# A change to a kernel

A Trainium2 kernel in Tile for eight cores. Each change is traced through the code before it is run; then its result is given, and at the end why.

## The inputs

From the reference program:

~~~python
kernel_name = 'mk_seq_preln_d1_jaxref_r8_4159b4'
~~~

The reference program's inputs, by name, type and shape, before any split over the cores:

~~~text
L0_attn_x: bfloat16 [8, 256, 256]
L0_attn_log_decay: bfloat16 [16]
L0_attn_Wq: bfloat16 [256, 256]
L0_attn_Wk: bfloat16 [256, 256]
L0_attn_Wv: bfloat16 [256, 256]
L0_attn_Wo: bfloat16 [256, 256]
L0_attn_Wg1: bfloat16 [256, 16]
L0_attn_Wg2: bfloat16 [16, 256]
L0_attn_norm_w: bfloat16 [256]
L0_ffn_router_w: bfloat16 [256, 8]
L0_ffn_gate_w: bfloat16 [8, 256, 512]
L0_ffn_up_w: bfloat16 [8, 256, 512]
L0_ffn_down_w: bfloat16 [8, 512, 256]
~~~

## The kernel

This version passes the check below.

~~~python
import concourse.bass as bass
from concourse import mybir
from concourse.libnrt import PhysicalAddress, get_dma_mask_from_physical, logical_to_physical_core_id
BF = mybir.dt.bfloat16
F32 = mybir.dt.float32
F16 = mybir.dt.float16
I32 = mybir.dt.int32
AF = mybir.ActivationFunctionType
ALU = mybir.AluOpType
AX = mybir.AxisListType
EPS = 1e-5
BIG = 16384.0
GROUP = [list(range(8))]
def input_shard_spec():
    return {"L0_attn_x": (("core_a", "core_b", "hbm"), None, None)}
def kernel(tc, ins, outs):
    nc = tc.nc
    V, S, G, T = nc.vector, nc.scalar, nc.gpsimd, nc.tensor
    out = outs[0]
    i = {k[3:]: v for k, v in ins.items()}
    with tc.sbuf_pool(name="sb", bufs=1) as sb, tc.psum_pool(name="ps", bufs=8) as pp, tc.manual_schedule():
        def st(shape, dt, name):
            return sb.tile(shape, dt, name=name)
        reuse = {F32: [], BF: []}
        def pt(dt=F32):
            if reuse[dt]:
                reuse[dt].append(reuse[dt].pop(0))
                return reuse[dt][-1]
            return pp.tile([128, 512 if dt == F32 else 1024], dt, name="ps", tag="ps")
        x = st([128, 2, 256], BF, "x")
        nc.sync.dma_start(out=x[:], in_=i["attn_x"][0].rearrange("(a p) d -> p a d", p=128))
        ldb = st([128, 16], BF, "ldb")
        nc.scalar.dma_start(out=ldb[:], in_=i["attn_log_decay"][:][None, :].broadcast_to([128, 16]))
        def wload(eng, name, cols):
            t = st([128, 2, cols], BF, "w_" + name)
            eng.dma_start(out=t[:], in_=i[name].rearrange("(k p) e -> p k e", p=128))
            return t
        wq = wload(nc.sync, "attn_Wq", 256)
        wk = wload(nc.sync, "attn_Wk", 256)
        wv = st([128, 2, 272], BF, "wv")
        nc.sync.dma_start(out=wv[:, :, 0:256], in_=i["attn_Wv"].rearrange("(k p) e -> p k e", p=128))
        nc.sync.dma_start(out=wv[:, :, 256:272], in_=i["attn_Wg1"].rearrange("(k p) e -> p k e", p=128))
        wg2 = st([48, 256], BF, "wg2")
        g1s = st([48, 256], BF, "g1s")
        G.memset(wg2[:], 0.0)
        G.memset(g1s[:], 0.0)
        for r in (0, 32):
            nc.sync.dma_start(out=wg2[r : r + 16, :], in_=i["attn_Wg2"][:, :])
        wo = wload(nc.sync, "attn_Wo", 256)
        rw = wload(nc.sync, "ffn_router_w", 8)
        nw16 = st([128, 2], BF, "nw16")
        nc.sync.dma_start(out=nw16[:], in_=i["attn_norm_w"].rearrange("(a p) -> p a", a=2))
        gw = st([128, 8, 2, 512], BF, "gw")
        uw = st([128, 8, 2, 512], BF, "uw")
        dw = st([128, 8, 4, 256], BF, "dw")
        for e in range(8):
            nc.sync.dma_start(out=gw[:, e], in_=i["ffn_gate_w"][e].rearrange("(k p) f -> p k f", p=128))
            nc.sync.dma_start(out=uw[:, e], in_=i["ffn_up_w"][e].rearrange("(k p) f -> p k f", p=128))
            nc.sync.dma_start(out=dw[:, e], in_=i["ffn_down_w"][e].rearrange("(k p) f -> p k f", p=128))
        small = dict(allow_small_or_imprecise_dtypes=True)
        onesb = st([128, 512], BF, "onesb")
        V.memset(onesb[:], 1.0)
        scr = st([128, 2], F32, "scr")
        V.memset(scr[:], 0.0)
        def table(func):
            S.activation(scr[:, 1:2], scr[:, 0:1], func)
        def warm(n, cols=512):
            p = pt()
            for _ in range(n):
                T.matmul(p[:, 0:cols], lhsT=onesb[:, 0:128], rhs=onesb[:, 0:cols], start=True, stop=True)
        table(AF.Exp)
        warm(3)
        onesf = st([128, 128], F32, "onesf")
        V.memset(onesf[:], 1.0)
        meanw = st([128, 128], BF, "meanw")
        V.memset(meanw[:], 1.0 / 256.0)
        blk = st([128, 8, 16], F32, "blk")
        V.memset(blk[:], 1.0)
        mhalf = st([128, 2], F32, "mhalf")
        V.memset(mhalf[:], -0.5)
        idb = st([128, 128], BF, "idb")
        G.affine_select(out=idb[:], in_=onesb[:, 0:128], pattern=[[-1, 128]], compare_op=ALU.is_equal, fill=0.0, base=0, channel_multiplier=1)
        dif = st([128, 32], F32, "dif")
        G.iota(dif[:], pattern=[[4, 32]], base=0, channel_multiplier=-1, **small)
        V.tensor_scalar(dif[:], dif[:], -3.0, None, ALU.max)
        c03 = st([128, 4], F32, "c03")
        G.iota(c03[:], pattern=[[1, 4]], base=0, channel_multiplier=0, **small)
        c41 = st([128, 32], F32, "c41")
        G.iota(c41[:], pattern=[[4, 32]], base=1, channel_multiplier=0, **small)
        for c, b in ((1, 0), (-1, 15)):
            G.affine_select(out=blk[:], in_=blk[:], pattern=[[-16 * c, 8], [0, 16]], compare_op=ALU.is_ge, fill=0.0, base=b, channel_multiplier=c)
        idf = st([128, 128], F32, "idf")
        ktz = st([128, 2, 8, 32], F32, "ktz")
        G.memset(ktz[:].rearrange("p a b c -> p (a b c)"), 0.0)
        G.affine_select(out=idf[:], in_=onesf[:], pattern=[[-1, 128]], compare_op=ALU.is_equal, fill=0.0, base=0, channel_multiplier=1)
        vz = st([128, 2, 2, 8, 32], F32, "vz")
        V.memset(vz[:].rearrange("p a b c d -> p (a b c d)"), 0.0)
        xt = st([128, 2, 256], BF, "xt")
        pxt = pt(BF)
        for k in range(2):
            for t in range(2):
                T.transpose(pxt[:, 256 * k + 128 * t : 256 * k + 128 * t + 128], x[:, t, 128 * k : 128 * k + 128], idb[:])
        S.copy(xt[:].rearrange("p a b -> p (a b)"), pxt[:, 0:512])
        def ln_var(srcs, nm):
            mv = st([128, 2, 2], F32, "mv" + nm)
            bs = [st([128, 6], F32, f"bs{nm}{t}") for t in range(2)]
            for t in range(2):
                V.bn_stats(bs[t][:], srcs[t])
            for t in range(2):
                V.bn_aggr(mv[:, t], bs[t][:])
            return mv
        mv1 = ln_var([x[:, 0], x[:, 1]], "1")
        rstd = st([128, 2], F32, "rstd")
        V.tensor_scalar(rstd[:], mv1[:, :, 1], EPS, None, ALU.add)
        ee = st([128, 648], F32, "ee")
        dpa = [ee[:, 0:256].rearrange("p (a b) -> p a b", a=8), ee[:, 320:576].rearrange("p (a b) -> p a b", a=8)]
        dqa = ee[:, 256:320].rearrange("p (a b) -> p a b", a=16)
        qa = ee[:, 576:640].rearrange("p (a b) -> p a b", a=2)
        qb = ee[:, 640:648].rearrange("p (a b) -> p a b", a=2)
        def outer(eng, dst, l, r):
            n, m = dst.shape[1], dst.shape[2]
            eng.tensor_tensor(dst, l.unsqueeze(2).broadcast_to([128, n, m]), r.unsqueeze(1).broadcast_to([128, n, m]), ALU.mult)
        ldm = st([128, 2, 8], F32, "ldm")
        ldc = st([128, 2], F32, "ldc")
        outer(G, dpa[0], ldb[:, 0:8], dif[:])
        G.tensor_tensor(ldm[:], ldb[:].rearrange("p (a b) -> p a b", a=2), blk[:, :, 0].unsqueeze(1).broadcast_to([128, 2, 8]), ALU.mult)
        outer(G, dqa, ldb[:], c03[:])
        G.tensor_tensor(rstd[:], rstd[:], mhalf[:], ALU.pow)
        S.activation(ee[:, 0:320], ee[:, 0:320], AF.Exp)
        outer(V, dpa[1], ldb[:, 8:16], dif[:])
        V.tensor_reduce(ldc[:], ldm[:], AX.X, ALU.add)
        outer(V, qa, ldc[:], c41[:])
        outer(V, qb, ldc[:], c03[:])
        S.activation(ee[:, 320:648], ee[:, 320:648], AF.Exp)
        warm(1)
        pmean = pt()
        for k in range(2):
            T.matmul(pmean[:, 0:256], lhsT=meanw[:], rhs=xt[:, k, :], start=(k == 0), stop=(k == 1))
        xc = st([128, 2, 256], F32, "xc")
        xhi = st([128, 2, 256], BF, "xhi")
        xlo = st([128, 2, 256], BF, "xlo")
        for k in range(2):
            V.tensor_tensor(xc[:, k], xt[:, k], pmean[:, 0:256], ALU.subtract)
            S.copy(xhi[:, k], xc[:, k])
        for k in range(2):
            V.tensor_tensor(xlo[:, k], xc[:, k], xhi[:, k], ALU.subtract)
        table(AF.Silu)
        warm(2)
        pR = pt()
        rb = st([128, 256], F32, "rb")
        for t in range(2):
            T.matmul(pR[:, 128 * t : 128 * t + 128], lhsT=rstd[:, t : t + 1].broadcast_to([128, 128]), rhs=idf[:], start=True, stop=True)
        V.tensor_copy(rb[:], pR[:, 0:256])
        par = st([128, 2], F32, "par")
        V.tensor_reduce(par[:, 0:1], blk[:, 0::2, 0:1].rearrange("p a b -> p (a b)"), AX.X, ALU.add)
        V.tensor_reduce(par[:, 1:2], blk[:, 1::2, 0:1].rearrange("p a b -> p (a b)"), AX.X, ALU.add)
        pq = [pt(), pt()]
        pk = [pt(), pt()]
        def proj_qk(h):
            n = 0
            for k in range(2):
                for xx in (xhi, xlo):
                    for dst, w in ((pq[h], wq), (pk[h], wk)):
                        T.matmul(dst[:, 0:256], lhsT=w[:, k, 128 * h : 128 * h + 128], rhs=xx[:, k, :], start=(n == 0), stop=(n == 3))
                    n += 1
        def proj_tok(dst, w, t):
            n = 0
            for k in range(2):
                for xx in (xhi, xlo):
                    T.matmul(dst, lhsT=xx[:, k, 128 * t : 128 * t + 128], rhs=w[:, k, :], start=(n == 0), stop=(n == 3))
                    n += 1
        proj_qk(0)
        proj_qk(1)
        qT = st([128, 2, 256], F32, "qT")
        ks = st([128, 2, 256], F32, "ks")
        kTm = [st([128, 2, 256], F32, f"kT{j}") for j in range(2)]
        def scale_qk(h):
            V.tensor_tensor(qT[:, h], pq[h][:, 0:256], rb[:], ALU.mult)
            V.tensor_tensor(ks[:, h], pk[h][:, 0:256], rb[:], ALU.mult)
        def silu_qk(h):
            S.activation(qT[:, h], qT[:, h], AF.Silu)
            for j in range(2):
                S.activation(kTm[j][:, h], ks[:, h], AF.Silu, scale=par[:, j : j + 1])
        dm = st([128, 16, 128], F32, "dm")
        def dm_mul(eng, g):
            eng.tensor_tensor(
                dm[:, 2 * g : 2 * g + 2].rearrange("p h (a b) -> p h a b", b=4),
                dpa[g // 4][:, 2 * (g % 4) : 2 * (g % 4) + 2].unsqueeze(3).broadcast_to([128, 2, 32, 4]),
                dqa[:, 2 * g : 2 * g + 2].unsqueeze(2).broadcast_to([128, 2, 32, 4]),
                ALU.mult,
            )
        def dm_sel(g):
            G.affine_select(out=dm[:, 2 * g : 2 * g + 2], in_=dm[:, 2 * g : 2 * g + 2], pattern=[[0, 2], [1, 128]], compare_op=ALU.is_ge, fill=0.0, base=0, channel_multiplier=-1)
        for g in range(4):
            dm_mul(G, g)
            dm_sel(g)
        scale_qk(0)
        silu_qk(0)
        scale_qk(1)
        silu_qk(1)
        for g in range(4, 8):
            dm_mul(V, g)
            dm_sel(g)
        pv = [pt(), pt()]
        proj_tok(pv[0][:, 0:272], wv, 0)
        scd = st([128, 16, 2, 128], F32, "scd")
        sc = {}
        def scores(h):
            sc[h] = [pt() for _ in range(4)]
            for j in range(2):
                for t in range(2):
                    for g in range(4):
                        T.matmul(
                            sc[h][g][:, 256 * j + 128 * t : 256 * j + 128 * t + 128],
                            lhsT=kTm[j][32 * g : 32 * g + 32, h, 128 * t : 128 * t + 128],
                            rhs=qT[32 * g : 32 * g + 32, h, 128 * t : 128 * t + 128],
                            start=True, stop=True, tile_position=(32 * g, 0),
                        )
        def decay(h, g, how):
            hd = 8 * h + 2 * g
            dmb = dm[:, hd : hd + 2].unsqueeze(2).broadcast_to([128, 2, 2, 128])
            s4 = sc[h][g][:].rearrange("p (j a b) -> p j a b", j=2, a=2)
            if how == "copy":
                S.copy(scd[:, hd : hd + 2], s4)
            elif how == "pool":
                G.tensor_tensor(scd[:, hd : hd + 2], scd[:, hd : hd + 2], dmb, ALU.mult)
            else:
                V.tensor_tensor(scd[:, hd : hd + 2], s4, dmb, ALU.mult)
        rx = st([128, 2, 272], BF, "rx")
        ro = st([128, 2, 264], F32, "ro")
        woT = st([128, 2, 256], BF, "woT")
        rcf = st([128, 2, 8], F32, "rcf")
        rm = st([128, 8], F32, "rm")
        blks = st([128, 8], F32, "blks")
        nwh = st([128, 2], F32, "nwh")
        og = st([128, 2, 256], F32, "og")
        sq = st([128, 2, 256], F32, "sq")
        on = st([128, 2, 256], F32, "on")
        rr = st([128, 2, 16], F32, "rr")
        rre = st([128, 2, 16, 16], F32, "rre")
        po = {}
        def o_T(h, *tt):
            if 0 in tt:
                po[h] = pt()
            for t in tt:
                if t == 1:
                    for g in range(4):
                        gs = slice(32 * g, 32 * g + 32)
                        T.matmul(po[h][gs, 128:256], lhsT=smk[gs, 32 * h : 32 * h + 32], rhs=qdT[gs, h], start=True, stop=False, tile_position=(32 * g, 32 * g), skip_group_check=True)
                for j in range(2):
                    for g in range(4):
                        T.matmul(
                            po[h][32 * g : 32 * g + 32, 128 * t : 128 * t + 128],
                            lhsT=vz[:, t, j, 4 * h + g, :],
                            rhs=scd[:, 8 * h + 2 * g + j, t],
                            start=(t == 0 and j == 0), stop=(j == 1), tile_position=(0, 32 * g), skip_group_check=True,
                        )
        def gate_o(h):
            V.scalar_tensor_tensor(og[:, h], th[:, 256 * h : 256 * h + 256], 1.0, po[h][:, 0:256], ALU.add, ALU.mult)
            S.activation(sq[:, h], og[:, h], AF.Square)
        def project(t, h):
            ts = slice(128 * t, 128 * t + 128)
            T.matmul(px[t][:, 0:264], lhsT=on[:, h, ts], rhs=ro[:, h, :], start=False, stop=(h == 1))
        scores(0)
        decay(0, 3, "copy")
        proj_tok(pv[1][:, 0:272], wv, 1)
        pkt = pt()
        proj_tok(pkt[:, 0:256], wk, 0)
        pr = pt()
        for k in range(2):
            T.matmul(pr[:, 0:8], lhsT=onesb[:, 0:128], rhs=rw[:, k, :], start=(k == 0), stop=(k == 1))
        decay(0, 0, "dve")
        g1 = st([128, 2, 16], F32, "g1")
        ktok = st([128, 16, 16], F32, "ktok")
        def silu_v(t):
            vv = pv[t][:, 0:256].rearrange("p (a j c) -> p j a c", a=8, j=2)
            for j in range(2):
                S.activation(vz[:, t, j, :, 16 * j : 16 * j + 16], vv[:, j], AF.Silu, scale=rstd[:, t : t + 1])
            S.activation(g1[:, t], pv[t][:, 256:272], AF.Copy, scale=rstd[:, t : t + 1])
        silu_v(0)
        S.activation(ktok[:], pkt[:, 0:256].rearrange("p (a b) -> p a b", a=16), AF.Silu, scale=rstd[:, 0:1])
        S.activation(rm[:], pr[:, 0:8], AF.Copy, scale=1.0 / 256.0)
        silu_v(1)
        decay(0, 1, "dve")
        decay(0, 2, "dve")
        decay(0, 3, "pool")
        scores(1)
        for j in range(2):
            V.tensor_tensor(ktz[:, j, :, 16 * j : 16 * j + 16], ktok[:, j::2, :], dm[:, j::2, 127:128].broadcast_to([128, 8, 16]), ALU.mult)
        qd = st([128, 2, 128], F32, "qd")
        G.tensor_tensor(
            qd[:].rearrange("p h (a b) -> p h a b", b=4), qa.unsqueeze(3).broadcast_to([128, 2, 32, 4]), qb.unsqueeze(2).broadcast_to([128, 2, 32, 4]), ALU.mult
        )
        pg1 = pt()
        for t in range(2):
            T.transpose(pg1[0:16, 128 * t : 128 * t + 128], g1[:, t], idf[:])
        S.copy(g1s[0:16], pg1[0:16, 0:256])
        decay(1, 3, "copy")
        decay(1, 0, "dve")
        V.tensor_tensor(g1s[32:48], pg1[0:16, 0:256], g1s[0:16], ALU.subtract)
        pkv = pt()
        for h in range(2):
            for g in range(4):
                for j in range(2):
                    T.matmul(
                        pkv[32 * g : 32 * g + 32, 32 * h : 32 * h + 32], lhsT=ktz[:, j, 4 * h + g, :], rhs=vz[:, 0, j, 4 * h + g, :],
                        start=(j == 0), stop=(j == 1), tile_position=(0, 32 * g), skip_group_check=True,
                    )
        smk = st([128, 64], F32, "smk")
        S.copy(smk[:], pkv[:, 0:64])
        o_T(0, 0)
        pg = pt()
        th = st([128, 512], F32, "th")
        for h in range(2):
            T.matmul(pg[:, 256 * h : 256 * h + 256], lhsT=wg2[:, 128 * h : 128 * h + 128], rhs=g1s[:], start=True, stop=True)
        S.activation(th[:], pg[:], AF.Tanh, scale=0.5)
        table(AF.Sqrt)
        qdT = st([128, 2, 128], F32, "qdT")
        V.tensor_tensor(qdT[:], qT[:, :, 128:256], qd[:], ALU.mult)
        decay(1, 3, "pool")
        decay(1, 1, "dve")
        decay(1, 2, "dve")
        G.memset(rx[:, 0, 128:256], 0.0)
        G.memset(rx[:, 1, 0:128], 0.0)
        G.tensor_copy(rx[:, 0, 0:128], idb[:])
        G.tensor_copy(rx[:, 1, 128:256], idb[:])
        G.tensor_tensor(rcf[:], rw[:], rm[:].unsqueeze(1).broadcast_to([128, 2, 8]), ALU.subtract)
        G.tensor_copy(rx[:, :, 256:264], rcf[:])
        G.tensor_tensor(rx[:, :, 264:272], rcf[:], rx[:, :, 256:264], ALU.subtract)
        G.tensor_copy(ro[:, :, 0:256], wo[:])
        o_T(0, 1)
        pw = pt(BF)
        for e in range(2):
            for d in range(2):
                T.transpose(pw[:, 256 * e + 128 * d : 256 * e + 128 * d + 128], wo[:, d, 128 * e : 128 * e + 128], idb[:])
        gate_o(0)
        V.tensor_copy(woT[:].rearrange("p a b -> p (a b)"), pw[:, 0:512])
        V.tensor_scalar(blks[:], blk[:, :, 0], 1.0 / 64.0, None, ALU.mult)
        V.tensor_scalar(nwh[:], nw16[:], 0.5, None, ALU.mult)
        o_T(1, 0, 1)
        gate_o(1)
        w8 = st([128, 8], F32, "w8")
        G.iota(w8[:], pattern=[[-1, 8]], base=8, channel_multiplier=0, **small)
        ut = st([128, 128], BF, "ut")
        G.affine_select(out=ut[:], in_=onesb[:, 0:128], pattern=[[1, 128]], compare_op=ALU.is_gt, fill=0.0, base=0, channel_multiplier=-1)
        eb = st([128, 8], BF, "eb")
        G.iota(eb[:], pattern=[[256, 8]], base=0, channel_multiplier=0, **small)
        G.affine_select(out=eb[:], in_=eb[:], pattern=[[0, 8]], compare_op=ALU.is_equal, fill=0.0, base=0, channel_multiplier=1)
        iov = st([128, 8, 64], F16, "iov")
        G.iota(iov[:], pattern=[[256, 8], [1, 64]], base=0, channel_multiplier=0, **small)
        thr = st([128, 8, 3], F32, "thr")
        G.iota(thr[:], pattern=[[0, 8], [64, 3]], base=64, channel_multiplier=0, **small)
        ovv = st([128, 8, 3], F32, "ovv")
        G.iota(ovv[:], pattern=[[256, 8], [64, 3]], base=64 - int(BIG), channel_multiplier=0, **small)
        ove = st([128, 8, 3], F32, "ove")
        G.iota(ove[:], pattern=[[1, 8], [0, 3]], base=0, channel_multiplier=0, **small)
        one24 = st([128, 24], F32, "one24")
        G.memset(one24[:], 1.0)
        pms = {}
        prb = {}
        def rms_sum(h):
            pms[h] = pt()
            for t in range(2):
                T.matmul(pms[h][:, 8 * t : 8 * t + 8], lhsT=sq[:, h, 128 * t : 128 * t + 128], rhs=blks[:], start=True, stop=True)
        def rms_root(h):
            V.tensor_scalar(rr[:, h], pms[h][:, 0:16], EPS, None, ALU.add)
            V.reciprocal(rr[:, h], rr[:, h])
            S.activation(rre[:, h], rr[:, h].unsqueeze(2).broadcast_to([128, 16, 16]), AF.Sqrt)
        def spread(h):
            prb[h] = pt()
            for t in range(2):
                T.transpose(prb[h][:, 128 * t : 128 * t + 128], rre[:, h, 8 * t : 8 * t + 8].rearrange("p a b -> p (a b)"), idf[:])
        def norm_o(h):
            V.scalar_tensor_tensor(on[:, h], og[:, h], nwh[:, h : h + 1], prb[h][:, 0:256], ALU.mult, ALU.mult)
        rms_sum(0)
        pwr = pt()
        for d in range(2):
            n = 0
            for e in range(2):
                for j in range(2):
                    T.matmul(pwr[:, 8 * d : 8 * d + 8], lhsT=woT[:, e, 128 * d : 128 * d + 128], rhs=rx[:, e, 256 + 8 * j : 264 + 8 * j], start=(n == 0), stop=(n == 3))
                    n += 1
        V.tensor_copy(ro[:, :, 256:264], pwr[:, 0:16].rearrange("p (d e) -> p d e", d=2))
        rms_root(0)
        px = [pt(), pt()]
        def residual(t):
            ts = slice(128 * t, 128 * t + 128)
            for k in range(2):
                T.matmul(px[t][:, 0:264], lhsT=xt[:, k, ts], rhs=rx[:, k, 0:264], start=(k == 0), stop=False)
                T.matmul(px[t][:, 256:264], lhsT=xt[:, k, ts], rhs=rx[:, k, 264:272], start=False, stop=(k == 1), skip_group_check=True)
        rms_sum(1)
        rms_root(1)
        table(AF.Silu)
        residual(0)
        spread(0)
        norm_o(0)
        residual(1)
        spread(1)
        norm_o(1)
        warm(2, 256)
        project(0, 0)
        project(0, 1)
        project(1, 0)
        project(1, 1)
        mv2 = st([128, 2, 2], F32, "mv2")
        bs2 = [st([128, 6], F32, f"bs2{t}") for t in range(2)]
        z = st([128, 2, 8], F32, "z")
        zz = st([128, 2, 8], F32, "zz")
        mz = st([128, 2], F32, "mz")
        ss = st([128, 2], F32, "ss")
        rstd2 = st([128, 2], F32, "rstd2")
        V.tensor_copy(z[:, 0], px[0][:, 256:264])
        V.bn_stats(bs2[0][:], px[0][:, 0:256])
        V.bn_stats(bs2[1][:], px[1][:, 0:256])
        V.bn_aggr(mv2[:, 0], bs2[0][:])
        V.tensor_copy(z[:, 1], px[1][:, 256:264])
        V.bn_aggr(mv2[:, 1], bs2[1][:])
        V.scalar_tensor_tensor(zz[:], z[:], -1.0, z[:], ALU.mult, ALU.max)
        V.tensor_tensor(zz[:], zz[:], z[:], ALU.mult)
        V.tensor_scalar(rstd2[:], mv2[:, :, 1], EPS, None, ALU.add)
        V.tensor_reduce(mz[:], zz[:], AX.X, ALU.max)
        V.tensor_scalar(ss[:], rstd2[:], 306.25, None, ALU.mult)
        G.tensor_tensor(rstd2[:], rstd2[:], mhalf[:], ALU.pow)
        warm(8, 256)
        V.tensor_tensor(mz[:], mz[:], ss[:], ALU.min)
        t8 = st([128, 2, 8], F32, "t8")
        wm = st([128, 2], F32, "wm")
        oh = st([128, 2, 8], BF, "oh")
        for t in range(2):
            V.scalar_tensor_tensor(t8[:, t], zz[:, t], mz[:, t : t + 1], w8[:], ALU.is_ge, ALU.mult)
        V.tensor_reduce(wm[:], t8[:], AX.X, ALU.max)
        nb2 = st([128, 2], F32, "nb2")
        for t in range(2):
            V.tensor_scalar(oh[:, t], w8[:], wm[:, t : t + 1], None, ALU.is_equal)
        V.scalar_tensor_tensor(nb2[:], mv2[:, :, 0], -1.0, rstd2[:], ALU.mult, ALU.mult)
        hb = st([128, 2, 256], BF, "hb")
        x1 = st([128, 2, 256], F32, "x1")
        for t in range(2):
            S.activation(hb[:, t], px[t][:, 0:256], AF.Identity, scale=rstd2[:, t : t + 1], bias=nb2[:, t : t + 1])
        pc = pt()
        for t in range(2):
            c = pc[:, 8 * t : 8 * t + 8]
            T.matmul(c, lhsT=onesb[:, 0:128], rhs=eb[:], start=True, stop=False)
            if t == 1:
                T.matmul(c, lhsT=onesb[:, 0:128], rhs=oh[:, 0], start=False, stop=False)
            T.matmul(c, lhsT=ut[:], rhs=oh[:, t], start=False, stop=True)
        for t in range(2):
            T.matmul(pc[:, 16:24], lhsT=onesb[:, 0:128], rhs=oh[:, t], start=(t == 0), stop=(t == 1))
        warm(4, 256)
        sl = st([128, 2], F32, "sl")
        tr = st([128, 2, 8], F32, "tr")
        for t in range(2):
            V.scalar_tensor_tensor(tr[:, t], pc[:, 8 * t : 8 * t + 8], 0.0, oh[:, t], ALU.add, ALU.mult, accum_out=sl[:, t : t + 1])
        pm = st([128, 2, 704], BF, "pm")
        for c in range(2):
            for t in range(2):
                V.tensor_scalar(pm[:, t, 256 * c : 256 * c + 256], iov[:, 4 * c : 4 * c + 4].rearrange("p a b -> p (a b)"), sl[:, t : t + 1], None, ALU.is_equal)
        fl = st([128, 24], F32, "fl")
        V.tensor_tensor(fl[:].rearrange("p (e r) -> p e r", r=3), pc[:, 16:24].unsqueeze(2).broadcast_to([128, 8, 3]), thr[:], ALU.is_gt)
        xs = st([128, 2, 704], BF, "xs")
        def dispatch(c0, c1):
            w = c1 - c0
            p = pt()
            for d in range(2):
                for t in range(2):
                    T.matmul(p[:, 256 * d : 256 * d + w], lhsT=hb[:, t, 128 * d : 128 * d + 128], rhs=pm[:, t, c0:c1], start=(t == 0), stop=(t == 1))
            S.copy(xs[:, 0, c0:c1], p[:, 0:w])
            V.tensor_copy(xs[:, 1, c0:c1], p[:, 256 : 256 + w])
        pmT = st([128, 7, 256], BF, "pmT")
        page = [(128 * k, 128) for k in range(4)] + [(512 + 64 * c, 64) for c in range(3)]
        def transposes(ks):
            p = pt(BF)
            for q, k in enumerate(ks):
                s0, w = page[k]
                for t in range(2):
                    T.transpose(p[0:w, 256 * q + 128 * t : 256 * q + 128 * t + 128], pm[:, t, s0 : s0 + w], idb[:])
            return p, ks
        def keep(p, ks):
            w = page[ks[0]][1]
            V.tensor_copy(pmT[0:w, ks[0] : ks[-1] + 1].rearrange("p a b -> p (a b)"), p[0:w, 0 : 256 * len(ks)])
        ob = st([128, 3], F32, "ob")
        oe = st([128, 3], F32, "oe")
        oei = st([128, 4], I32, "oei")
        t24 = st([128, 6, 24], F32, "t24")
        rk = st([128, 24], F32, "rk")
        gk = st([128, 24], F32, "gk")
        so = st([128, 2, 3], F32, "so")
        def find(c):
            V.scalar_tensor_tensor(t24[:, 3 + c], gk[:], float(c + 1), ove[:].rearrange("p e r -> p (e r)"), ALU.is_equal, ALU.mult, accum_out=oe[:, c : c + 1])
            V.scalar_tensor_tensor(t24[:, c], gk[:], float(c + 1), ovv[:].rearrange("p e r -> p (e r)"), ALU.is_equal, ALU.mult, accum_out=ob[:, c : c + 1])
        def place(c):
            for t in range(2):
                V.tensor_scalar(so[:, t, c : c + 1], ob[:, c : c + 1], -1.0, sl[:, t : t + 1], ALU.mult, ALU.add)
            V.tensor_scalar(so[:, :, c], so[:, :, c], -BIG, None, ALU.add)
            for t in range(2):
                V.tensor_scalar(pm[:, t, 512 + 64 * c : 576 + 64 * c], iov[:, 0, :], so[:, t, c : c + 1], None, ALU.is_equal)
        dispatch(0, 256)
        V.tensor_tensor_scan(rk[:], one24[:], fl[:], 0.0, ALU.mult, ALU.add)
        dispatch(256, 512)
        V.tensor_tensor(gk[:], rk[:], fl[:], ALU.mult)
        find(0)
        V.tensor_copy(oei[:, 0:1], oe[:, 0:1])
        V.tensor_copy(oei[:, 3:4], rk[:, 23:24])
        pT = transposes([0, 1, 2, 3])
        er = nc.sync.value_load(oei[0:1, 0:1], min_val=0, max_val=7)
        gwo = st([128, 2, 512], BF, "gwo")
        uwo = st([128, 2, 512], BF, "uwo")
        dwo = st([128, 4, 256], BF, "dwo")
        for dst, w in ((gwo, gw), (uwo, uw), (dwo, dw)):
            nc.sync.dma_start(out=dst[:].rearrange("p a b -> p (a b)"), in_=w[:, bass.ds(er, 1)].rearrange("p e a b -> p (e a b)"))
        ys = st([128, 7, 256], BF, "ys")
        def wsel(w, wo_, e):
            return w[:, e] if isinstance(e, int) else wo_[:] if e is None else w[:, bass.ds(e, 1)].rearrange("p e a b -> p (e a) b")
        def gate_up(k, experts):
            pgt = pt()
            pup = pt()
            for dst, w, wo_ in ((pgt, gw, gwo), (pup, uw, uwo)):
                for j, e in enumerate(experts):
                    for m in range(4):
                        for kk in range(2):
                            T.matmul(dst[:, 256 * j + 64 * m : 256 * j + 64 * m + 64], lhsT=wsel(w, wo_, e)[:, kk, 128 * m : 128 * m + 128], rhs=xs[:, kk, page[k][0] + 64 * j : page[k][0] + 64 * j + 64], start=(kk == 0), stop=(kk == 1))
            return pgt, pup
        def act_gate(pgu, n):
            sg = sb.tile([128, 512], BF, name="sg", tag="sg", bufs=3)
            S.activation(sg[:, 0:n], pgu[0][:, 0:n], AF.Silu)
            return sg
        def mul_up(pgu, sg, n):
            hh = sb.tile([128, 512], BF, name="hh", tag="hh", bufs=3)
            V.tensor_tensor(hh[:, 0:n], pgu[1][:, 0:n], sg[:, 0:n], ALU.mult)
            return hh
        def down(k, experts, hh):
            py = pt()
            for m in range(4):
                for j, e in enumerate(experts):
                    T.matmul(py[64 * j : 64 * j + 64, 0:256], lhsT=hh[:, 256 * j + 64 * m : 256 * j + 64 * m + 64], rhs=wsel(dw, dwo, e)[:, m, :], start=(m == 0), stop=(m == 3), tile_position=(0, 64 * j), skip_group_check=True)
            w = 64 * len(experts)
            S.copy(ys[0:w, k], py[0:w, 0:256])
        chunks = [[2 * k, 2 * k + 1] for k in range(4)] + [[None]]
        gu, sg, hh = {}, {}, {}
        def up(k):
            gu[k] = gate_up(k, chunks[k])
            sg[k] = act_gate(gu[k], 256 * len(chunks[k]))
        def mul(k):
            hh[k] = mul_up(gu[k], sg[k], 256 * len(chunks[k]))
        pf = []
        def combine(k):
            w = page[k][1]
            if not pf:
                pf.extend([pt(), pt()])
            for t in range(2):
                T.matmul(pf[t][:, 0:256], lhsT=pmT[0:w, k, 128 * t : 128 * t + 128], rhs=ys[0:w, k], start=(k == 0), stop=(k == 4))
        pb = st([128, 2], F32, "pb")
        up(0)
        up(1)
        for t in range(2):
            S.copy(x1[:, t], px[t][:, 0:256])
        mul(0)
        keep(*pT)
        place(0)
        down(0, chunks[0], hh[0])
        mul(1)
        up(2)
        dispatch(512, 576)
        pT = transposes([4])
        keep(*pT)
        V.tensor_reduce(pb[:], z[:], AX.X, ALU.max)
        V.tensor_tensor(pb[:], pb[:], rstd2[:], ALU.mult)
        V.tensor_scalar(pb[:], pb[:], 17.5, None, ALU.min)
        down(1, chunks[1], hh[1])
        S.activation(pb[:], pb[:], AF.Tanh, scale=0.5)
        up(3)
        mul(2)
        V.tensor_scalar(pb[:], pb[:], 0.5, 0.5, ALU.mult, ALU.add)
        down(2, chunks[2], hh[2])
        up(4)
        mul(3)
        combine(0)
        combine(1)
        down(3, chunks[3], hh[3])
        mul(4)
        combine(2)
        down(4, chunks[4], hh[4])
        combine(3)
        combine(4)
        many = nc.values_load(oei[0:1, 3:4], engines=(mybir.EngineType.PE, mybir.EngineType.Activation, mybir.EngineType.DVE), min_val=0, max_val=3)
        with tc.If(many > 1):
            reuse[F32], reuse[BF] = [pt() for _ in range(4)], [pt(BF)]
            for c in (1, 2):
                find(c)
                V.tensor_copy(oei[:, c : c + 1], oe[:, c : c + 1])
                place(c)
            for c in (1, 2):
                dispatch(512 + 64 * c, 576 + 64 * c)
                keep(*transposes([4 + c]))
                e1 = nc.tensor.value_load(oei[0:1, c : c + 1], min_val=0, max_val=7)
                p2 = gate_up(4 + c, [e1])
                h2 = mul_up(p2, act_gate(p2, 256), 256)
                down(4 + c, [e1], h2)
            for t in range(2):
                p = pt()
                for c in (1, 2):
                    T.matmul(p[:, 0:256], lhsT=pmT[0:64, 4 + c, 128 * t : 128 * t + 128], rhs=ys[0:64, 4 + c], start=(c == 1), stop=(c == 2))
                V.scalar_tensor_tensor(x1[:, t], p[:, 0:256], pb[:, t : t + 1], x1[:, t], ALU.mult, ALU.add)
        ob_t = [st([128, 256], BF, f"ob_t{t}") for t in range(2)]
        every = [st([128, 8, 256], BF, f"every{t}") for t in range(2)]
        for t in range(2):
            V.scalar_tensor_tensor(ob_t[t][:], pf[t][:, 0:256], pb[:, t : t + 1], x1[:, t], ALU.mult, ALU.add)
        with tc.collective(replica_groups=GROUP, shared_outs=[every[0][:], every[1][:]], sems=2) as cc:
            recv = cc.sems
            for arm in tc.SwitchCoreId([mybir.EngineType.Pool, mybir.EngineType.SP, mybir.EngineType.Activation]):
                rank = arm.logical % 8
                root = logical_to_physical_core_id(arm.logical - rank, arm.node_id_4, trn_type="TRN2")
                dst = PhysicalAddress.from_phys(root, node_id=arm.node_id_4)
                for t in range(2):
                    cc.remote_dma(
                        every[t][:, rank], ob_t[t][:], remote_sem=recv[t], pid=dst.pnc, routing_id=dst.rid,
                        dma_engine_mask=get_dma_mask_from_physical(arm.pa.phys, root),
                    )
                if rank == 0:
                    chip = [logical_to_physical_core_id(arm.logical + r, arm.node_id_4, trn_type="TRN2") for r in range(8)]
                    total = sum(bin(get_dma_mask_from_physical(c, root)).count("1") for c in chip)
                    for t in range(2):
                        cc.wait_inc(recv[t], total, acquire=[every[t][:]])
                    for t in range(2):
                        (nc.sync if t == 0 else nc.scalar).dma_start(out=out.rearrange("r (a p) d -> p a r d", p=128)[:, t], in_=every[t][:])
~~~

## The check

Each version is built for the chip and then run in the instruction-level simulator with its race detector on. The run must end, and the outputs must be finite and agree with the reference within bounds. A version can fail by a data race, a semaphore race, a deadlock, NaN or inf, wrong values, a read of memory that it has not written, or a refusal by the build. The simulator fills memory that was never written with NaN and refuses most reads of bytes that still belong to an earlier tile. Tile gives a tile its slot at its first write; tiles of one tag take their slots in the order in which the code first writes them, while other ready work may be reordered; a deadlock over slots is found when the kernel is built.

## Change 1, to the kernel above

~~~diff
--- before.py
+++ after.py
@@ -80,18 +80,21 @@
         V.memset(mhalf[:], -0.5)
         idb = st([128, 128], BF, "idb")
         G.affine_select(out=idb[:], in_=onesb[:, 0:128], pattern=[[-1, 128]], compare_op=ALU.is_equal, fill=0.0, base=0, channel_multiplier=1)
-        dif = st([128, 32], F32, "dif")
-        G.iota(dif[:], pattern=[[4, 32]], base=0, channel_multiplier=-1, **small)
+        dif = st([128, 16], F32, "dif")
+        for c in (0, 64):
+            G.iota(dif[c : c + 64], pattern=[[4, 16]], base=0, channel_multiplier=-1, **small)
         V.tensor_scalar(dif[:], dif[:], -3.0, None, ALU.max)
         c03 = st([128, 4], F32, "c03")
+        c14 = st([128, 4], F32, "c14")
+        G.iota(c14[:], pattern=[[1, 4]], base=1, channel_multiplier=0, **small)
         G.iota(c03[:], pattern=[[1, 4]], base=0, channel_multiplier=0, **small)
-        c41 = st([128, 32], F32, "c41")
-        G.iota(c41[:], pattern=[[4, 32]], base=1, channel_multiplier=0, **small)
+        c4 = st([128, 17], F32, "c4")
+        G.iota(c4[:], pattern=[[4, 17]], base=0, channel_multiplier=0, **small)
         for c, b in ((1, 0), (-1, 15)):
             G.affine_select(out=blk[:], in_=blk[:], pattern=[[-16 * c, 8], [0, 16]], compare_op=ALU.is_ge, fill=0.0, base=b, channel_multiplier=c)
         idf = st([128, 128], F32, "idf")
-        ktz = st([128, 2, 8, 32], F32, "ktz")
-        G.memset(ktz[:].rearrange("p a b c -> p (a b c)"), 0.0)
+        ktz = st([128, 2, 2, 8, 32], F32, "ktz")
+        G.memset(ktz[:].rearrange("p t a b c -> p (t a b c)"), 0.0)
         G.affine_select(out=idf[:], in_=onesf[:], pattern=[[-1, 128]], compare_op=ALU.is_equal, fill=0.0, base=0, channel_multiplier=1)
         vz = st([128, 2, 2, 8, 32], F32, "vz")
         V.memset(vz[:].rearrange("p a b c d -> p (a b c d)"), 0.0)
@@ -112,11 +115,11 @@
         mv1 = ln_var([x[:, 0], x[:, 1]], "1")
         rstd = st([128, 2], F32, "rstd")
         V.tensor_scalar(rstd[:], mv1[:, :, 1], EPS, None, ALU.add)
-        ee = st([128, 648], F32, "ee")
-        dpa = [ee[:, 0:256].rearrange("p (a b) -> p a b", a=8), ee[:, 320:576].rearrange("p (a b) -> p a b", a=8)]
-        dqa = ee[:, 256:320].rearrange("p (a b) -> p a b", a=16)
-        qa = ee[:, 576:640].rearrange("p (a b) -> p a b", a=2)
-        qb = ee[:, 640:648].rearrange("p (a b) -> p a b", a=2)
+        ee = st([128, 362], F32, "ee")
+        dpa = [ee[:, 0:128].rearrange("p (a b) -> p a b", a=8), ee[:, 192:320].rearrange("p (a b) -> p a b", a=8)]
+        dqa = ee[:, 128:192].rearrange("p (a b) -> p a b", a=16)
+        qa = ee[:, 320:354].rearrange("p (a b) -> p a b", a=2)
+        qb = ee[:, 354:362].rearrange("p (a b) -> p a b", a=2)
         def outer(eng, dst, l, r):
             n, m = dst.shape[1], dst.shape[2]
             eng.tensor_tensor(dst, l.unsqueeze(2).broadcast_to([128, n, m]), r.unsqueeze(1).broadcast_to([128, n, m]), ALU.mult)
@@ -126,12 +129,12 @@
         G.tensor_tensor(ldm[:], ldb[:].rearrange("p (a b) -> p a b", a=2), blk[:, :, 0].unsqueeze(1).broadcast_to([128, 2, 8]), ALU.mult)
         outer(G, dqa, ldb[:], c03[:])
         G.tensor_tensor(rstd[:], rstd[:], mhalf[:], ALU.pow)
-        S.activation(ee[:, 0:320], ee[:, 0:320], AF.Exp)
+        S.activation(ee[:, 0:192], ee[:, 0:192], AF.Exp)
         outer(V, dpa[1], ldb[:, 8:16], dif[:])
         V.tensor_reduce(ldc[:], ldm[:], AX.X, ALU.add)
-        outer(V, qa, ldc[:], c41[:])
-        outer(V, qb, ldc[:], c03[:])
-        S.activation(ee[:, 320:648], ee[:, 320:648], AF.Exp)
+        outer(V, qa, ldc[:], c4[:])
+        outer(V, qb, ldc[:], c14[:])
+        S.activation(ee[:, 192:362], ee[:, 192:362], AF.Exp)
         warm(1)
         pmean = pt()
         for k in range(2):
@@ -181,51 +184,50 @@
             S.activation(qT[:, h], qT[:, h], AF.Silu)
             for j in range(2):
                 S.activation(kTm[j][:, h], ks[:, h], AF.Silu, scale=par[:, j : j + 1])
-        dm = st([128, 16, 128], F32, "dm")
+        dm = st([128, 16, 64], F32, "dm")
         def dm_mul(eng, g):
             eng.tensor_tensor(
-                dm[:, 2 * g : 2 * g + 2].rearrange("p h (a b) -> p h a b", b=4),
-                dpa[g // 4][:, 2 * (g % 4) : 2 * (g % 4) + 2].unsqueeze(3).broadcast_to([128, 2, 32, 4]),
-                dqa[:, 2 * g : 2 * g + 2].unsqueeze(2).broadcast_to([128, 2, 32, 4]),
+                dm[:, 4 * g : 4 * g + 4].rearrange("p h (a b) -> p h a b", b=4),
+                dpa[g // 2][:, 4 * (g % 2) : 4 * (g % 2) + 4].unsqueeze(3).broadcast_to([128, 4, 16, 4]),
+                dqa[:, 4 * g : 4 * g + 4].unsqueeze(2).broadcast_to([128, 4, 16, 4]),
                 ALU.mult,
             )
         def dm_sel(g):
-            G.affine_select(out=dm[:, 2 * g : 2 * g + 2], in_=dm[:, 2 * g : 2 * g + 2], pattern=[[0, 2], [1, 128]], compare_op=ALU.is_ge, fill=0.0, base=0, channel_multiplier=-1)
-        for g in range(4):
+            for c in (0, 64):
+                d = dm[c : c + 64, 4 * g : 4 * g + 4]
+                G.affine_select(out=d, in_=d, pattern=[[0, 4], [1, 64]], compare_op=ALU.is_ge, fill=0.0, base=0, channel_multiplier=-1)
+        for g in range(2):
             dm_mul(G, g)
             dm_sel(g)
         scale_qk(0)
         silu_qk(0)
         scale_qk(1)
         silu_qk(1)
-        for g in range(4, 8):
+        for g in range(2, 4):
             dm_mul(V, g)
             dm_sel(g)
         pv = [pt(), pt()]
         proj_tok(pv[0][:, 0:272], wv, 0)
-        scd = st([128, 16, 2, 128], F32, "scd")
+        scd = st([128, 16, 2, 64], F32, "scd")
         sc = {}
         def scores(h):
             sc[h] = [pt() for _ in range(4)]
             for j in range(2):
                 for t in range(2):
-                    for g in range(4):
-                        T.matmul(
-                            sc[h][g][:, 256 * j + 128 * t : 256 * j + 128 * t + 128],
-                            lhsT=kTm[j][32 * g : 32 * g + 32, h, 128 * t : 128 * t + 128],
-                            rhs=qT[32 * g : 32 * g + 32, h, 128 * t : 128 * t + 128],
-                            start=True, stop=True, tile_position=(32 * g, 0),
-                        )
-        def decay(h, g, how):
+                    for c in range(2):
+                        tok = slice(128 * t + 64 * c, 128 * t + 64 * c + 64)
+                        for g in range(4):
+                            T.matmul(
+                                sc[h][g][64 * c : 64 * c + 64, 128 * j + 64 * t : 128 * j + 64 * t + 64],
+                                lhsT=kTm[j][32 * g : 32 * g + 32, h, tok], rhs=qT[32 * g : 32 * g + 32, h, tok],
+                                start=True, stop=True, tile_position=(32 * g, 64 * c),
+                            )
+        def decay(h, g):
             hd = 8 * h + 2 * g
-            dmb = dm[:, hd : hd + 2].unsqueeze(2).broadcast_to([128, 2, 2, 128])
-            s4 = sc[h][g][:].rearrange("p (j a b) -> p j a b", j=2, a=2)
-            if how == "copy":
-                S.copy(scd[:, hd : hd + 2], s4)
-            elif how == "pool":
-                G.tensor_tensor(scd[:, hd : hd + 2], scd[:, hd : hd + 2], dmb, ALU.mult)
-            else:
-                V.tensor_tensor(scd[:, hd : hd + 2], s4, dmb, ALU.mult)
+            V.tensor_tensor(
+                scd[:, hd : hd + 2], sc[h][g][:, 0:256].rearrange("p (j t b) -> p j t b", j=2, t=2),
+                dm[:, hd : hd + 2].unsqueeze(2).broadcast_to([128, 2, 2, 64]), ALU.mult,
+            )
         rx = st([128, 2, 272], BF, "rx")
         ro = st([128, 2, 264], F32, "ro")
         woT = st([128, 2, 256], BF, "woT")
@@ -239,22 +241,21 @@
         rr = st([128, 2, 16], F32, "rr")
         rre = st([128, 2, 16, 16], F32, "rre")
         po = {}
-        def o_T(h, *tt):
-            if 0 in tt:
-                po[h] = pt()
-            for t in tt:
-                if t == 1:
-                    for g in range(4):
-                        gs = slice(32 * g, 32 * g + 32)
-                        T.matmul(po[h][gs, 128:256], lhsT=smk[gs, 32 * h : 32 * h + 32], rhs=qdT[gs, h], start=True, stop=False, tile_position=(32 * g, 32 * g), skip_group_check=True)
+        def o_T(h):
+            po[h] = pt()
+            for b in range(4):
+                t, c = b // 2, b % 2
+                cols = slice(64 * b, 64 * b + 64)
                 for j in range(2):
                     for g in range(4):
                         T.matmul(
-                            po[h][32 * g : 32 * g + 32, 128 * t : 128 * t + 128],
-                            lhsT=vz[:, t, j, 4 * h + g, :],
-                            rhs=scd[:, 8 * h + 2 * g + j, t],
-                            start=(t == 0 and j == 0), stop=(j == 1), tile_position=(0, 32 * g), skip_group_check=True,
+                            po[h][32 * g : 32 * g + 32, cols], lhsT=vz[64 * c : 64 * c + 64, t, j, 4 * h + g, :], rhs=scd[64 * c : 64 * c + 64, 8 * h + 2 * g + j, t],
+                            start=(b == 0 and j == 0), stop=(b == 0 and j == 1), tile_position=(64 * c, 32 * g), skip_group_check=True,
                         )
+                for g in range(4):
+                    gs = slice(32 * g, 32 * g + 32)
+                    if b:
+                        T.matmul(po[h][gs, cols], lhsT=smk[gs, b - 1, 32 * h : 32 * h + 32], rhs=qdT[gs, h, 64 * b - 64 : 64 * b], start=False, stop=True, tile_position=(32 * g, 32 * g), skip_group_check=True)
         def gate_o(h):
             V.scalar_tensor_tensor(og[:, h], th[:, 256 * h : 256 * h + 256], 1.0, po[h][:, 0:256], ALU.add, ALU.mult)
             S.activation(sq[:, h], og[:, h], AF.Square)
@@ -262,64 +263,76 @@
             ts = slice(128 * t, 128 * t + 128)
             T.matmul(px[t][:, 0:264], lhsT=on[:, h, ts], rhs=ro[:, h, :], start=False, stop=(h == 1))
         scores(0)
-        decay(0, 3, "copy")
         proj_tok(pv[1][:, 0:272], wv, 1)
         pkt = pt()
         proj_tok(pkt[:, 0:256], wk, 0)
+        n = 0
+        for k in range(2):
+            for xx in (xhi, xlo):
+                T.matmul(pkt[0:64, 256:512], lhsT=xx[:, k, 128:192], rhs=wk[:, k, :], start=(n == 0), stop=(n == 3))
+                n += 1
         pr = pt()
         for k in range(2):
             T.matmul(pr[:, 0:8], lhsT=onesb[:, 0:128], rhs=rw[:, k, :], start=(k == 0), stop=(k == 1))
-        decay(0, 0, "dve")
+        decay(0, 0)
+        decay(0, 1)
         g1 = st([128, 2, 16], F32, "g1")
-        ktok = st([128, 16, 16], F32, "ktok")
+        ktok = st([128, 2, 16, 16], F32, "ktok")
         def silu_v(t):
             vv = pv[t][:, 0:256].rearrange("p (a j c) -> p j a c", a=8, j=2)
             for j in range(2):
                 S.activation(vz[:, t, j, :, 16 * j : 16 * j + 16], vv[:, j], AF.Silu, scale=rstd[:, t : t + 1])
             S.activation(g1[:, t], pv[t][:, 256:272], AF.Copy, scale=rstd[:, t : t + 1])
         silu_v(0)
-        S.activation(ktok[:], pkt[:, 0:256].rearrange("p (a b) -> p a b", a=16), AF.Silu, scale=rstd[:, 0:1])
+        S.activation(ktok[:, 0], pkt[:, 0:256].rearrange("p (a b) -> p a b", a=16), AF.Silu, scale=rstd[:, 0:1])
+        S.activation(ktok[0:64, 1], pkt[0:64, 256:512].rearrange("p (a b) -> p a b", a=16), AF.Silu, scale=rstd[0:64, 1:2])
         S.activation(rm[:], pr[:, 0:8], AF.Copy, scale=1.0 / 256.0)
         silu_v(1)
-        decay(0, 1, "dve")
-        decay(0, 2, "dve")
-        decay(0, 3, "pool")
+        decay(0, 2)
+        decay(0, 3)
         scores(1)
-        for j in range(2):
-            V.tensor_tensor(ktz[:, j, :, 16 * j : 16 * j + 16], ktok[:, j::2, :], dm[:, j::2, 127:128].broadcast_to([128, 8, 16]), ALU.mult)
-        qd = st([128, 2, 128], F32, "qd")
+        for t, w in ((0, 128), (1, 64)):
+            for j in range(2):
+                V.tensor_tensor(ktz[0:w, t, j, :, 16 * j : 16 * j + 16], ktok[0:w, t, j::2, :], dm[0:w, j::2, 63:64].broadcast_to([w, 8, 16]), ALU.mult)
+        qd = st([128, 2, 64], F32, "qd")
         G.tensor_tensor(
-            qd[:].rearrange("p h (a b) -> p h a b", b=4), qa.unsqueeze(3).broadcast_to([128, 2, 32, 4]), qb.unsqueeze(2).broadcast_to([128, 2, 32, 4]), ALU.mult
+            qd[:].rearrange("p h (a b) -> p h a b", b=4), qa[:, :, 0:16].unsqueeze(3).broadcast_to([128, 2, 16, 4]), qb.unsqueeze(2).broadcast_to([128, 2, 16, 4]), ALU.mult
         )
         pg1 = pt()
         for t in range(2):
             T.transpose(pg1[0:16, 128 * t : 128 * t + 128], g1[:, t], idf[:])
         S.copy(g1s[0:16], pg1[0:16, 0:256])
-        decay(1, 3, "copy")
-        decay(1, 0, "dve")
+        pkv = pt()
+        for b, (t, c) in enumerate(((0, 0), (0, 1), (1, 0))):
+            rows = slice(64 * c, 64 * c + 64)
+            for h in range(2):
+                for g in range(4):
+                    for j in range(2):
+                        T.matmul(
+                            pkv[32 * g : 32 * g + 32, 64 * b + 32 * h : 64 * b + 32 * h + 32], lhsT=ktz[rows, t, j, 4 * h + g, :], rhs=vz[rows, t, j, 4 * h + g, :],
+                            start=(j == 0), stop=(j == 1), tile_position=(64 * c, 32 * g), skip_group_check=True,
+                        )
+        smk = st([128, 3, 64], F32, "smk")
+        S.copy(smk[:].rearrange("p a b -> p (a b)"), pkv[:, 0:192])
+        for b in (1, 2):
+            for h in range(2):
+                hs = slice(32 * h, 32 * h + 32)
+                V.scalar_tensor_tensor(smk[:, b, hs], smk[:, b - 1, hs], qa[:, h, 16:17], smk[:, b, hs], ALU.mult, ALU.add)
+        qdT = st([128, 2, 192], F32, "qdT")
+        V.tensor_tensor(
+            qdT[:].rearrange("p h (b t) -> p h b t", b=3), qT[:, :, 64:256].rearrange("p h (b t) -> p h b t", b=3), qd[:].unsqueeze(2).broadcast_to([128, 2, 3, 64]), ALU.mult
+        )
         V.tensor_tensor(g1s[32:48], pg1[0:16, 0:256], g1s[0:16], ALU.subtract)
-        pkv = pt()
-        for h in range(2):
-            for g in range(4):
-                for j in range(2):
-                    T.matmul(
-                        pkv[32 * g : 32 * g + 32, 32 * h : 32 * h + 32], lhsT=ktz[:, j, 4 * h + g, :], rhs=vz[:, 0, j, 4 * h + g, :],
-                        start=(j == 0), stop=(j == 1), tile_position=(0, 32 * g), skip_group_check=True,
-                    )
-        smk = st([128, 64], F32, "smk")
-        S.copy(smk[:], pkv[:, 0:64])
-        o_T(0, 0)
+        decay(1, 0)
+        decay(1, 1)
         pg = pt()
         th = st([128, 512], F32, "th")
         for h in range(2):
             T.matmul(pg[:, 256 * h : 256 * h + 256], lhsT=wg2[:, 128 * h : 128 * h + 128], rhs=g1s[:], start=True, stop=True)
         S.activation(th[:], pg[:], AF.Tanh, scale=0.5)
         table(AF.Sqrt)
-        qdT = st([128, 2, 128], F32, "qdT")
-        V.tensor_tensor(qdT[:], qT[:, :, 128:256], qd[:], ALU.mult)
-        decay(1, 3, "pool")
-        decay(1, 1, "dve")
-        decay(1, 2, "dve")
+        decay(1, 2)
+        decay(1, 3)
         G.memset(rx[:, 0, 128:256], 0.0)
         G.memset(rx[:, 1, 0:128], 0.0)
         G.tensor_copy(rx[:, 0, 0:128], idb[:])
@@ -328,7 +341,7 @@
         G.tensor_copy(rx[:, :, 256:264], rcf[:])
         G.tensor_tensor(rx[:, :, 264:272], rcf[:], rx[:, :, 256:264], ALU.subtract)
         G.tensor_copy(ro[:, :, 0:256], wo[:])
-        o_T(0, 1)
+        o_T(0)
         pw = pt(BF)
         for e in range(2):
             for d in range(2):
@@ -337,7 +350,7 @@
         V.tensor_copy(woT[:].rearrange("p a b -> p (a b)"), pw[:, 0:512])
         V.tensor_scalar(blks[:], blk[:, :, 0], 1.0 / 64.0, None, ALU.mult)
         V.tensor_scalar(nwh[:], nw16[:], 0.5, None, ALU.mult)
-        o_T(1, 0, 1)
+        o_T(1)
         gate_o(1)
         w8 = st([128, 8], F32, "w8")
         G.iota(w8[:], pattern=[[-1, 8]], base=8, channel_multiplier=0, **small)
~~~

### Trace

1. Hunks in order.
 - Constants: `dif` becomes [128,16], made by two iotas; `c14` is new; `c41` becomes `c4` [128,17]; `ktz` gains a `t` axis.
 - `ee` shrinks to 362 columns, and `dpa`, `dqa`, `qa`, `qb` and both Exp ranges move.
 - `dm` becomes [128,16,64], with selects on partition halves.
 - `scd`, `scores` and `decay` go to 64-token chunks; the copy and pool decays go.
 - `o_T` runs four blocks into `po[h]` on row tiles 0 and 64, plus carried-state matmuls.
 - `pkt` gains columns 256:512; `ktok` gains `t`.
 - `pkv` holds three states, `smk` is [128,3,64], a scan over chunks is added, and `qdT` is [128,2,192].
 - `pg` now comes before `po[0]`, and `o_T(0)` and `o_T(1)` are single calls.

2. `ee` ranges. `dpa[0]` is 0:128 (8x16), `dqa` 128:192 (16x4), `dpa[1]` 192:320, `qa` 320:354 (2x17), `qb` 354:362 (2x4). Exp covers 0:192 after `outer(G, dpa[0]…)` and `outer(G, dqa…)`, then 192:362 after the three V calls. Every byte is written before its Exp.

3. Decay values. Is `dm` right for both halves? With channels counted from the slice start, `dif` is 4a-p for p 0..63, clamped at -3. Times the `c03` factor, the exponent is i-p wherever i>=p, and `dm_sel` zeros the rest. The Trainium skill does not say how iota or affine_select counts channels on a slice starting at 64. Both instructions use `[c : c + 64]` with the same base, so the intent is consistent; a small doubt stays. Start partition 64 is a quadrant edge.

4. `dm_mul`, g=0 and g=3. Heads 0:4 take `dpa[0][:,0:4]`; heads 12:16 take `dpa[1][:,4:8]`. The view is [128,4,16,4] on each side, and 16*4=64 fills the row.

5. Scores. For h=0, j=1, t=1, c=1, the output is partitions 64:128, columns 192:256 of `sc[0][g]`, from tokens 192:256. Each g has its own bank, so one bank sees only row tile 32g; c picks the column tile. `decay` reads columns 0:256 over all 128 partitions, all written. `scd[64c…, hd, t]` then holds keys of chunk (t,c) against its queries.

6. `pkt` holds two groups. `proj_tok` finishes columns 0:256 before the second group opens in 256:512. The second group's first flag clears bits, not data, in quadrants 0 and 1, and the first group adds nothing later. Readers take `pkt[:, 0:256]` and `pkt[0:64, 256:512]`, both written.

7. Partial tiles. `ktok[64:128, 1]` is never written. Its reader uses `ktok[0:w, t…]` with w=64 at t=1. `ktz` is memset whole, and `pkv` takes t=1 only with rows 0:64. No unwritten read arises.

8. State arithmetic. `dm[…, 63:64]` decays each key to its chunk end. `qa[:, h, 16:17]` is exp(64·ld) for head p//16, matching `pkv` partition 32g+16j+d. b=1 gives S1 + D·S0 and b=2 carries it on. `qd` is exp(ld·(i+1)) from `c4` 0:16 and `c14`. `qdT` column 64b-64 matches query chunk b. The values are right.

9. Slots of tag `ps`, eight of them. Number pq0=1, pk0=2, pq1=3, pk1=4, pv0=5, sc0=6..9, pv1=10, pkt=11, pr=12, sc1=13..16, pg1=17, pkv=18, pg=19, po0=20, pw=21, po1=22. With the tiles before it released, it is enough for tile 16 that 8 is released, read by `decay(0, 2)`; for 17 that 9 is, `decay(0, 3)`; for 18 that pv1 is, `silu_v(1)`; for 20 that pr is, the `rm` activation; for 21 that 13 is, `decay(1, 0)`. Each reader stands earlier in the code. DVE runs ktz, the smk scan, qdT, then the g1s subtract; ACT runs the smk copy before `th`. No cycle forms.

10. `po[h]` accumulation flags. Block 0 has `start=(b == 0 and j == 0)` once per quadrant g, clearing that bank × quadrant. Blocks 1..3 find clear bits at j=0, overwrite, then add at j=1, and the state matmul adds with `start=False`. Within issue order the sums are right.

11. Row tiles in `po[h]`. Can two different row tiles write one bank × quadrant at once? Block 0 uses `tile_position=(64 * c, 32 * g)` with c=0: array rows 0:64, quadrant g. Block 1 uses c=1: rows 64:128, the same quadrant g of the same bank. Only matmuls of other columns stand between them, and no wait. After block 1, the carried matmul for g=0 sits at (0,0) with K=32, on rows disjoint from 64:128, and adds into the very columns that block 1 wrote.

12. The Trainium skill's PSUM page says that different row tiles may not access one bank at the same time, that software must order them, and that two row tiles writing one bank × quadrant were measured to raise a collision at four or more fp32 columns. Here 64 columns are written. Queue order between TensorE instructions does not close it: Tile's same-bank ordering leaves two TensorE instructions with queue order only, which is not enough across row tiles.

13. The old `o_T` compared. Its state matmuls at (32g, 32g) went to separate quadrants, and its intra matmuls used all 128 rows, so they overlapped every row group. No two disjoint row tiles met in one quadrant. The new exposure comes from the change.

14. `pkv` meets it earlier. The b=0 pass runs c=0 at (0,32g), sixteen matmuls; b=1 runs c=1 at (64,32g) into the same bank and the same quadrants. Quadrant 0's last write in b=0 is h=1, g=0, j=1, six matmuls before b=1's first write there. Those six lie in other column tiles, which may run concurrently, so they order nothing. b=2 returns to rows 0:64. Columns differ by 64b, but the conflict goes by bank × quadrant.

15. Remaining places: `n`, `w` and `c` reused at kernel level are rebound or local in later functions. 64x32 and 32x64 tiles start at multiples of 32 and 64, as operand partitions do.

16. Weighing. Arithmetic, slots and written ranges hold. The fault met first is the pair of row tiles in `pkv`, then the same in `po[0]`; nothing printed orders them. Whether the detector models this is not shown, so a pass stays possible. Next is the channel base on partition halves. The forecast is a PSUM bank conflict.

Verdict before the run: it fails with a data race (chance of passing: 42 in 100).

### Result

The version failed with a data race.

~~~text
concourse.bass_interp.WorkerRaceCondition: Worker process crashed during simulation: 1 (exit code 1), 2 (exit code 1), 3 (exit code 1), 4 (exit code 1), 5 (exit code 1), 6 (exit code 1), 7 (exit code 1), 8 (exit code 1)
Worker 1 raised bass_rust.PsumBankConflict: PSUM bank conflict (core 0): PE WRITE(ps_423) and the earlier PE WRITE(ps_423) both use PSUM bank 0, partitions 0-31, and nothing orders them: the earlier instruction is PE instruction #170 and engine PE is only synchronized with PE instructions through #126. PSUM collision: two Tensor Engine matmuls from different row tiles (stationary operands at SBUF partitions 0 and 64, tiling mode 64x32) write the same PSUM bank quadrant (partitions 0-31 and 0-31) without ordering. The PE array runs different row tiles of one tiling mode concurrently; on trn2 th [cut]
Prior Instruction I-433 :  PE Matmult out=[dt.float32@ps_423_set+32:[[512, 32], [1, 32]]] in=[dt.float32@vz_187_set+384:[[1024, 64], [1, 32]], dt.float32@ktz_184_set+384:[[1024, 64], [1, 32]]] start_tensor_calc=False stop_tensor_calc=True tile_size=(64, 32) tile_position=(0, 0)  layer=timed_kernel
Current Instruction I-440 :  PE Matmult out=[dt.float32@ps_423_set+64:[[512, 32], [1, 32]]] in=[dt.float32@vz_187_set+65536:[[1024, 64], [1, 32]], dt.float32@ktz_184_set+65536:[[1024, 64], [1, 32]]] start_tensor_calc=True stop_tensor_calc=False tile_size=(64, 32) tile_position=(64, 0)  layer=timed_kernel
Prior Instruction Traceback:
File "kernel.py", line 311, in kernel
T.matmul(
Current Instruction Traceback:
File "kernel.py", line 311, in kernel
T.matmul(
(The other workers' errors are in this exception's 
~~~

## Trying a fix

Steps 12 and 14 found this: I-433 is the `b=0` matmul at row tile 0, I-440 the `b=1` matmul at row tile 64, both in `ps_423`, partitions 0-31. The repair gives each row tile its own bank in `pkv`, and in `po[h]` by step 11.

~~~diff
--- before.py
+++ after.py
@@ -243,5 +243,5 @@
         po = {}
         def o_T(h):
-            po[h] = pt()
+            po[h] = [pt(), pt()]
             for b in range(4):
                 t, c = b // 2, b % 2
@@ -250,13 +250,15 @@
                     for g in range(4):
                         T.matmul(
-                            po[h][32 * g : 32 * g + 32, cols], lhsT=vz[64 * c : 64 * c + 64, t, j, 4 * h + g, :], rhs=scd[64 * c : 64 * c + 64, 8 * h + 2 * g + j, t],
-                            start=(b == 0 and j == 0), stop=(b == 0 and j == 1), tile_position=(64 * c, 32 * g), skip_group_check=True,
+                            po[h][c][32 * g : 32 * g + 32, cols], lhsT=vz[64 * c : 64 * c + 64, t, j, 4 * h + g, :], rhs=scd[64 * c : 64 * c + 64, 8 * h + 2 * g + j, t],
+                            start=(t == 0 and j == 0), stop=(b == 0 and j == 1), tile_position=(64 * c, 32 * g), skip_group_check=True,
                         )
                 for g in range(4):
                     gs = slice(32 * g, 32 * g + 32)
                     if b:
-                        T.matmul(po[h][gs, cols], lhsT=smk[gs, b - 1, 32 * h : 32 * h + 32], rhs=qdT[gs, h, 64 * b - 64 : 64 * b], start=False, stop=True, tile_position=(32 * g, 32 * g), skip_group_check=True)
+                        T.matmul(po[h][c][gs, cols], lhsT=smk[gs, b - 1, 32 * h : 32 * h + 32], rhs=qdT[gs, h, 64 * b - 64 : 64 * b], start=False, stop=True, tile_position=(32 * g, 32 * g), skip_group_check=True)
         def gate_o(h):
-            V.scalar_tensor_tensor(og[:, h], th[:, 256 * h : 256 * h + 256], 1.0, po[h][:, 0:256], ALU.add, ALU.mult)
+            for c in range(2):
+                ogc, thc, poc = [a.rearrange("p (t c w) -> p t c w", t=2, c=2)[:, :, c] for a in (og[:, h], th[:, 256 * h : 256 * h + 256], po[h][c][:, 0:256])]
+                V.scalar_tensor_tensor(ogc, thc, 1.0, poc, ALU.add, ALU.mult)
             S.activation(sq[:, h], og[:, h], AF.Square)
         def project(t, h):
@@ -303,5 +305,5 @@
             T.transpose(pg1[0:16, 128 * t : 128 * t + 128], g1[:, t], idf[:])
         S.copy(g1s[0:16], pg1[0:16, 0:256])
-        pkv = pt()
+        pkv = [pt(), pt()]
         for b, (t, c) in enumerate(((0, 0), (0, 1), (1, 0))):
             rows = slice(64 * c, 64 * c + 64)
@@ -310,9 +312,10 @@
                     for j in range(2):
                         T.matmul(
-                            pkv[32 * g : 32 * g + 32, 64 * b + 32 * h : 64 * b + 32 * h + 32], lhsT=ktz[rows, t, j, 4 * h + g, :], rhs=vz[rows, t, j, 4 * h + g, :],
+                            pkv[c][32 * g : 32 * g + 32, 64 * b + 32 * h : 64 * b + 32 * h + 32], lhsT=ktz[rows, t, j, 4 * h + g, :], rhs=vz[rows, t, j, 4 * h + g, :],
                             start=(j == 0), stop=(j == 1), tile_position=(64 * c, 32 * g), skip_group_check=True,
                         )
         smk = st([128, 3, 64], F32, "smk")
-        S.copy(smk[:].rearrange("p a b -> p (a b)"), pkv[:, 0:192])
+        for b in range(3):
+            S.copy(smk[:, b], pkv[b % 2][:, 64 * b : 64 * b + 64])
         for b in (1, 2):
             for h in range(2):
~~~

Each 64-row tile now meets only its own bank, and the first block in each `po[h][c]` clears its bits. Three more `ps` tiles are drawn; recounted over eight slots, every needed last reader still stands earlier in the code. The remaining risk is the carried-state matmul, tiled 32x32, beside 64x32 writes in one quadrant: the message speaks of one tiling mode, but it is cut. A pass is likelier than not. Chance of passing: 77 in 100.

The patched version passed the check.

The pass confirms that two row tiles in one bank were the fault and that the mixed 32x32 and 64x32 tiles pass the check; the patched version was not run on a chip. The patch cures `pkv`. The `po[h]` split was not tested alone. The patch separates the row tiles by bank and not by a wait between them. It keeps the 64-token chunks, and costs three more `ps` tiles, two more `smk` copies and one more vector instruction in each `gate_o`.

## Why change 1 failed

The rule is on the Trainium skill's PSUM page: different row tiles of one tiling mode may not write one bank × quadrant unordered, whatever the columns.

Before the change, each `pkv` matmul contracted over all 128 partitions at `tile_position=(0, 32 * g)`, so one row tile served each quadrant.

A chip would be exposed too: the page measured error 1004 at four or more fp32 columns, and each `pkv` matmul writes 32.

The trace in hindsight. The forecast was right. Step 14 decided it by naming `pkv`, quadrant 0 and the two writes, and step 12 supplied the rule.

Step 16's doubt "Whether the detector models this is not shown" is settled: it does. The `po[0]` fault of step 11 was not reached; its 64x32 pair is gone from the patched version. Step 11's carried matmul, a 32x32 tile beside 64x32 tiles in one bank, remains there and passed the simulator; how mixed modes behave on a chip stays open. Step 3's channel doubt is settled for the simulator, since the patched version keeps those selects.

To carry over. When a change splits the contraction so that matmuls of one tiling mode sit at different row positions, list for each PSUM bank and quadrant which row tiles write it, and look for a separate bank per row tile or a wait that orders the two writes; different columns and TensorE queue order do not separate them.
